# A change to a kernel

A Trainium2 kernel in raw Bass. Each change is traced through the code before it is run; then its result is given, and at the end why.

## The inputs

From the reference program:

~~~python
kernel_name = 'mk_perceiver_d2_seqx_r4_c86b9d'
~~~

The reference program's inputs, by name, type and shape:

~~~text
x: float32 [32, 64, 256]
ctx_768: float32 [32, 256, 192]
mask_BxS2_bk0: bool [32, 256]
L0_xattn_W_q: float32 [256, 512]
L0_xattn_W_k: float32 [192, 512]
L0_xattn_W_v: float32 [192, 512]
L0_xattn_W_o: float32 [512, 256]
L0_xattn_b_o: float32 [256]
L0_attn_wq: float32 [256, 256]
L0_attn_wk_a: float32 [64, 256]
L0_attn_wk_b: float32 [256, 64]
L0_attn_wv_a: float32 [64, 256]
L0_attn_wv_b: float32 [256, 64]
L0_attn_wo: float32 [256, 256]
L0_ffn_weight: float32 [256, 256]
L0_ffn_ln_gamma: float32 [256]
L0_ffn_ln_beta: float32 [256]
L1_xattn_Wq: float32 [256, 256]
L1_xattn_bq: float32 [256]
L1_xattn_Wk: float32 [256, 192]
L1_xattn_bk: float32 [256]
L1_xattn_Wv: float32 [256, 192]
L1_xattn_bv: float32 [256]
L1_xattn_Wo: float32 [256, 256]
L1_xattn_bo: float32 [256]
L1_attn_ln_scale: float32 [256]
L1_attn_ln_bias: float32 [256]
L1_attn_W_hidden: float32 [256, 1024]
L1_attn_b_hidden: float32 [1024]
L1_attn_W_qk: float32 [256, 128]
L1_attn_b_qk: float32 [128]
L1_attn_os_weight: float32 [2, 128]
L1_attn_os_bias: float32 [2, 128]
L1_attn_W_out: float32 [512, 256]
L1_attn_b_out: float32 [256]
L1_ffn_router_w: float32 [160, 256]
L1_ffn_expert_bias: float32 [160]
L1_ffn_w_gate: float32 [160, 128, 256]
L1_ffn_w_down: float32 [160, 256, 128]
L1_ffn_w_gate_shared: float32 [128, 256]
L1_ffn_w_down_shared: float32 [256, 128]
~~~

## The kernel

This version passes the check below. Parts that the changes do not touch are left out, as marked.

~~~python
from contextlib import ExitStack
from math import sqrt
import numpy as np
import concourse.bass as bass
from concourse import mybir
F32 = mybir.dt.float32
I32 = mybir.dt.int32
U32 = mybir.dt.uint32
U8 = mybir.dt.uint8
ALU = mybir.AluOpType
ACT = mybir.ActivationFunctionType
AX = mybir.AxisListType
P = 128
BATCHES, SEQ, DIM = 32, 64, 256
CTX, CDIM = 256, 192
TILES = BATCHES * SEQ // P
H0, D0 = 8, 64
H1, D1 = 16, 16
TOKENS = BATCHES * SEQ
EXPERTS, TOPK, INTER = 160, 8, 128
PAGE = 64
SLOTS = 32
DEEP = SLOTS // 8
PAIRS = TOKENS * TOPK
TURNS = -(-((PAIRS + EXPERTS * (PAGE - 1)) // PAGE) // SLOTS)
PAGES = SLOTS * TURNS
BLOCKS = PAGES // 2
DOUBLES = BLOCKS // 2
UNITS = DOUBLES // 2
AT_SP = 2
ROWS = PAGES * PAGE
CHUNKS = -(-PAGES // P)
PAGE_BITS = 9
NEAR = 4
WIDE = 272
NEG = -3.4028234663852886e38
# ... lines 37 to 50 left out
    "clearing": (84.50, 107.19, 129.01, 149.72, 172.86, 196.87, 220.23, 242.04, 267.16, 289.64, 311.89, 332.60, 355.74, 379.31, 402.89, 424.70),
    "half1": (54.97, 57.84, 58.06, 58.72, 59.38, 60.48, 62.03),
    "project": (59.60, 59.82, 62.47, 62.91, 65.11, 66.21, 66.65, 67.09, 67.97, 69.08),
    "prepare": (68.19, 70.18, 70.40, 73.04, 75.03, 75.25),
    "keys_values": (357.94, 431.75, 436.82, 438.58, 441.45, 442.10, 442.11, 446.96, 461.28, 505.13),
    "contexts": (-117.99, 28.75, 30.08),
    "contexts_out": (29.86, 31.40, 34.26),
}
ORDER2 = {
    "keys_values": (-42.97, 143.67, 151.25, 161.85, 162.60, 166.38, 166.39, 173.20, 177.37, 180.02),
    "stage_c": (114.52, 117.55, 127.77, 129.67, 132.32, 132.70, 137.62, 139.13, 139.89, 142.92, 147.84),
    "scores0": (180.40,),
    "softmax2": (181.53, 186.46, 213.71, 216.36),
    "softmax1": (180.78, 184.94, 191.00, 197.81),
    "softmax0": (179.26, 184.56, 204.63, 209.93),
    "softmax3": (182.29, 193.65, 201.22, 208.41),
    "mix": (189.48, 212.96, 220.53, 223.94, 227.72, 229.61, 231.51, 231.89, 238.70),
    "softmax4": (196.30, 199.71, 218.26, 219.01),
    "scores1": (192.51,),
    "softmax5": (197.43, 205.38, 207.28, 212.20),
    "softmax7": (200.84, 209.55, 214.85, 224.69),
    "softmax6": (205.76, 217.12, 222.04, 228.10),
    "stage_e": (236.81, 253.84, 259.14, 262.55, 270.12, 271.64, 274.29, 275.80, 276.56, 276.94, 278.45, 278.83, 279.21, 281.86, 282.62, 283.37, 284.13, 286.40, 287.92, 288.30, 290.19, 292.84, 293.97, 295.11, 303.44),
    "stage_f": (300.79, 301.55, 302.30, 304.20, 305.71, 307.23, 311.01, 316.69, 320.48, 322.37, 332.59, 339.41, 343.95, 346.60, 352.28, 376.51, 377.64, 388.62, 391.27, 410.58),
    "count_pages": (333.73,),
    "common_in": (963.70, 1108.32, 1171.92, 1185.18, 1357.43, 1441.86, 1506.98, 1604.65),
    "order_pages": (1289.67, 1305.95, 1428.23, 1450.95, 1555.44, 1588.75, 1761.77),
    "common_turn": (1123.84, 1140.50, 1153.75, 1198.05, 1293.83, 1305.19, 1328.28, 1356.68),
    "common_up": (1135.58, 1151.48, 1276.42, 1326.01, 1338.13, 1352.13, 1481.23, 1489.18),
    "common_down": (1189.72, 1215.84, 1371.44, 1418.39, 1491.45, 1532.34, 1620.55, 1625.48),
    "common_out": (1199.18, 1316.55, 1327.15, 1449.43, 1463.44, 1477.83, 1636.08, 1782.97),
}
class Chain:
    def __init__(self, nc, ctx, eng, name):
        self.eng, self.sem, self.n = eng, ctx.enter_context(nc.semaphore(name)), 0
    def link(self, ins):
        self.n += 1
        ins.then_inc(self.sem, 1)
        self.eng.wait_ge(self.sem, self.n)
    def reset(self):
        if self.n:
            self.eng.sem_clear(self.sem)
        self.n = 0
def constants():
    ident = np.eye(P, dtype=np.float32)
    inv = 1.0 / 10000.0 ** (np.arange(0, D1, 2, dtype=np.float32) / D1)
    ang = np.arange(H1, dtype=np.float32)[:, None] * inv[None, :].astype(np.float32)
    rope = np.stack([np.cos(ang), np.sin(ang)]).astype(np.float32).reshape(1, 2 * P)
    return {
        "c_ident": ident, "c_head": (np.arange(P)[:, None] // D1 % 2 == np.arange(2)[None, :]).astype(np.float32), "c_rope": rope,
        "c_half": (np.arange(P)[:, None] // 64 == np.arange(2)[None, :]).astype(np.float32).repeat(D1, axis=1),
        "c_tri": np.triu(np.ones((P, P), np.float32), 1),
        "c_ones": np.ones((P, P), np.float32),
# ... lines 104 to 109 left out
def bc(ap, axis, n):
    shape = list(ap.shape)
    shape[axis] = n
    return ap.broadcast_to(shape)
def phase2_weights(a, sb):
    loads = []
    def const(dst, src):
        loads.append((dst, src))
    def weights(name, rows, cols, p=P):
        w = sb(name, [p, rows // p, cols])
        const(w[:, :, :], a[name].rearrange("(c p) n -> p c n", p=p))
        return w
    def spread(name, n):
        w = sb(name, [P, n])
        const(w[:, :], bc(a[name].rearrange("(a n) -> a n", a=1), 0, P))
        return w
    def column(name, n):
        w = sb(name, [P, n])
        const(w[:, :], a[name])
        return w
    wf = weights("wf", DIM, DIM)
    wqd, wod = weights("wqd", DIM, DIM), weights("wod", DIM, DIM)
# ... lines 132 to 150 left out
    tern = sb("tern", [P, 2, DIM])
    return (tern, wf, wqd, wod, wka, wkb, wva, wvb, bqd, bkd, bvd, bod, lns, lnb, wh, bh, bg, wqk, bqk, osw, osb, wout, bout,
            wgs, wds, wr, be, tri, ones, owner, page, pairs, half), loads
class Turns:
    def __init__(self, nc, sem, name, plan):
        self.name, self.plan = name, plan
        self.sem = {e: sem(f"{name}_{e}") for e in ("pe", "dve", "act", "pool")}
        self.per, self.at = plan.get(name, ({e: 0 for e in self.sem}, {}))
        self.n, self.seen = {}, {}
    def done(self, i, e, ins, event):
        n = self.n.setdefault(i, {k: 0 for k in self.sem})
        n[e] += 1
        assert self.at.get(event, (e, n[e])) == (e, n[e]) and not any(v[e] for k, v in self.n.items() if k > i), (self.name, event, i)
        self.seen[event] = (e, n[e])
        self.plan[self.name] = (n, self.seen)
        ins.then_inc(self.sem[e], 1)
    def wait(self, eng, events, i):
        if i >= 0:
            e, k = max(self.at.get(event, ("pe", 1)) for event in ([events] if isinstance(events, str) else events))
            eng.wait_ge(self.sem[e], i * self.per[e] + k)
def weave(parts, order):
    due = []
    for start, name, part in parts:
        next(part)
        due.append([start + order[name][0], len(due), start, part, 0, order[name]])
    while due:
        due.sort()
        first = due[0]
        if next(first[3], due) is due:
            due.remove(first)
        else:
            first[4] += 1
            first[0] = max(first[0], first[2] + first[5][first[4]])
def later_keys(nc, a, G, D, bank, cT, kT, vv, weights, s_ctx):
    pe, act, sp = nc.tensor, nc.scalar, nc.sync
    wka, wkb, wva, wvb, bkd = weights
    def keys_values(i, banks_free=None):
        z = i % 2
        yield
        G.wait(sp, "v3", i - 2)
        sp.dma_start(cT[z][:, :, :], a["ctx2"][i]).then_inc(s_ctx[z], 16)
        yield
        pe.wait_ge(s_ctx[z], (i // 2 + 1) * 16)
        if i == 0:
            banks_free()
        for m in range(2):
            D.wait(pe, f"e{4 + m}", i - 1)
            pe.matmul(bank[m][:, :], wka[:, 0, m * P:(m + 1) * P], cT[z][:, 0, :], start=True, stop=False)
        yield
        for m in range(2):
            r = slice(64 * m, 64 * m + 64)
            G.done(i, "pe", pe.matmul(bank[m][:, :], wkb[r, 0, m * P:(m + 1) * P], cT[z][r, 1, :], start=False, stop=True), f"k{m}")
        for m in range(2):
            yield
            G.wait(act, f"k{m}", i)
            D.wait(act, "s1", i - 2)
            G.done(i, "act", act.activation(kT[z][:, m, :], bank[m][:, :], ACT.Identity, bias=bkd[:, m:m + 1]), f"k{m}e")
        yield
        for m in range(2):
            D.wait(pe, f"e{6 + m}", i - 1)
        for t in range(2):
            yield
            cols = slice(t * DIM, (t + 1) * DIM)
            for m in range(2):
                q = 2 * m + t
                pe.matmul(bank[2 + m][:, cols], cT[z][:, 0, q * P:(q + 1) * P], wva[:, 0, :], start=True, stop=False)
            for m in range(2):
                q, r = 2 * m + t, slice(64 * m, 64 * m + 64)
                G.done(i, "pe", pe.matmul(bank[2 + m][:, cols], cT[z][r, 1, q * P:(q + 1) * P], wvb[r, 0, :], start=False, stop=True), f"v{q}")
        for m in range(2):
            yield
            G.wait(act, f"v{2 * m + 1}", i)
            D.wait(act, "pv", i - 2)
            G.done(i, "act", act.copy(vv[z][:, 2 * m:2 * m + 2, :], bank[2 + m][:, :].rearrange("p (c n) -> p c n", c=2)), f"v{m}e")
    return keys_values
def phase2(nc, a, turns, keys_values, routes, rings, sem, bank, X, XN, ident, small, dchain, pool_waits, resident, kT, vv, qs, qb, bg2, sc):
    tops, rates, spots, table, xs_d, xf_d = routes
    ex, pT, xw, slot_id, w, xgT, (hidden, h), s_rows, s_table, s_w = rings
    pe, dve, act, pool, sp = nc.tensor, nc.vector, nc.scalar, nc.gpsimd, nc.sync
    ph = ExitStack()
    with ph:
        def sb(name, shape, dt=F32):
            return ph.enter_context(nc.sbuf_tensor(name, shape, dt))
        def pair(name, shape, dt=F32):
            return [sb(f"{name}{z}", shape, dt) for z in range(2)]
        (tern, wf, wqd, wod, wka, wkb, wva, wvb, bqd, bkd, bvd, bod, lns, lnb, wh, bh, bg, wqk, bqk, osw, osb, wout, bout,
         wgs, wds, wr, be, tri, ones, owner, page, pairs, half) = resident
# ... lines 238 to 270 left out
        before = pair("before", [P, EXPERTS])
        more = sb("more", [P, EXPERTS])
        need = sb("need", [P, EXPERTS])
        grown = sb("grown", [P, 2, EXPERTS])
        ends = pair("ends", [P, 1 + EXPERTS])
        room, lift, origin = sb("room", [P, EXPERTS]), sb("lift", [P, EXPERTS]), sb("origin", [P, EXPERTS])
# ... lines 277 to 312 left out
        C, D, E, F, R, G = turns
        V, W, Y = (Count(nc, sem, n) for n in ("common_turn", "common_up", "common_down"))
        def halves(b):
            return b[:, 0:2 * P].rearrange("p (c n) -> p c n", c=2)
        def mean_var(S, i, st, x, name, scale=1.0, shift=1e-5):
            link(dve.bn_stats(st[:, 0:6], x))
            link(dve.bn_aggr(st[:, 6:8], st[:, 0:6]))
            S.done(i, "dve", dve.tensor_scalar(st[:, 8:9], st[:, 7:8], scale, shift, ALU.mult, ALU.add), name)
        def power(st):
            return pool.tensor_tensor(st[:, 9:10], st[:, 8:9], small[:, 0:1], ALU.pow)
        def stage_c(i):
            z = i % 2
# ... lines 325 to 332 left out
            C.wait(dve, "yc", i - 1)
            C.done(i, "dve", dve.tensor_scalar(xqT[:, :, :], halves(bank[4]), sc[:, 5:6], sc[:, 6:7], ALU.min, ALU.max), "xqTe")
            yield
            C.wait(pe, "xqTe", i)
# ... lines 337 to 397 left out
        def softmax(i, u):
# ... lines 399 to 415 left out
            elif u == 0:
                D.wait(pe, "norm", i - 1)
                C.wait(pe, "qx", min(i + 1, TILES - 1))
            else:
                E.wait(pe, "x4", i - 1)
            for q in range(4):
                last = pe.transpose(bk[:, q * P:(q + 1) * P], ex[:, u, q * P:(q + 1) * P], ident[:, :])
            D.done(i, "pe", last, f"pT{u}")
            yield
            eng, en, copy = (dve, "dve", dve.tensor_copy) if u == 6 else (act, "act", act.copy)
            D.wait(eng, f"pT{u}", i)
            D.wait(eng, "pv", i - 1)
            D.done(i, en, copy(pT[:, u, :], bk[:, :]), f"pT{u}e")
        def mix(i):
# ... lines 430 to 453 left out
            for m in range(2):
                for b in range(2):
                    at = (2 * m + b) * P
                    for kc in range(2):
                        q = 2 * b + kc
                        for hp in range(4):
                            u = 4 * m + hp
                            last = pe.matmul(bank[4][32 * hp:32 * hp + 32, at:at + P], vv[z][:, q, 32 * u:32 * u + 32],
                                             pT[:, u, q * P:(q + 1) * P], start=(kc == 0), stop=(kc == 1))
            D.done(i, "pe", last, "pv")
            yield
            D.wait(act, "recT", i)
            D.wait(act, "norm", i - 1)
            D.done(i, "act", act.copy(recT[:, :], bank[5][:, :]), "recTe")
            yield
            D.wait(dve, "pv", i)
            D.wait(dve, "recTe", i)
            D.done(i, "dve", dve.tensor_tensor(both[:, :], bank[4][:, :], recT[:, :], ALU.mult), "norm")
# ... lines 472 to 483 left out
        def stage_e(j):
# ... lines 485 to 591 left out
            E.wait(dve, "av", j)
            E.wait(dve, "yo", j - 1)
            E.done(j, "dve", dve.scalar_tensor_tensor(out=og[:, :], in0=bank[6][:, :], scalar=0.25, in1=gu[:, :, :].rearrange("p c n -> p (c n)"), op0=ALU.mult, op1=ALU.mult), "og")
            yield
            E.wait(pe, "og", j)
            for c in range(4):
                last = pe.matmul(bank[6][:, 0:DIM], og[:, c * P:(c + 1) * P], wout[:, c, :], start=(c == 0), stop=(c == 3))
            E.done(j, "pe", last, "yo")
            yield
            E.wait(dve, "yo", j)
            E.wait(dve, "xbE", j)
            E.done(j, "dve", dve.tensor_tensor(X[:, j, :], bank[6][:, 0:DIM], xbE[:, :], ALU.add), "x5")
# ... lines 604 to 620 left out
            E.done(j, "pool", pool.tensor_copy(xw[z][:, :, DIM:DIM + 1].bitcast(U32).rearrange("p k o -> p (k o)"),
                                               pairs[:, j * TOPK:(j + 1) * TOPK]), "xw")
        def grow(j):
            R.wait(pool, "spot", j)
            R.wait(pool, "ids", j - 1)
            pool.tensor_scalar(grown[:, 0, :], need[:, :], float(PAGE), None, ALU.mult)
            step(pool.tensor_tensor(grown[:, 1, :], more[:, :], fresh[:, 1, :], ALU.mult))
            pool.tensor_tensor(room[:, :], room[:, :], grown[:, 0, :], ALU.add)
            pool.tensor_tensor(lift[:, :], lift[:, :], grown[:, 0, :], ALU.add)
            R.done(j, "pool", pool.tensor_tensor(origin[:, :], origin[:, :], grown[:, 1, :], ALU.add), "grown")
        def stage_f(j):
            z = j % 2
# ... lines 633 to 678 left out
            R.wait(dve, "rank", j)
            R.wait(dve, "grown", j - 1)
            dve.tensor_copy(ends[z][:, 0:1], ends[1 - z][:, EXPERTS:EXPERTS + 1])
            link(dve.tensor_tensor(gap, after, room[:, :], ALU.subtract))
            link(dve.tensor_scalar(more[:, :], gap, 0.0, None, ALU.is_gt))
            link(dve.scalar_tensor_tensor(out=need[:, :], in0=gap, scalar=float(PAGE), in1=more[:, :], op0=ALU.is_gt, op1=ALU.add))
            link(dve.tensor_tensor_scan(ends[z][:, 1:], ones_e[:, :], need[:, :], ends[1 - z][:, EXPERTS:EXPERTS + 1], ALU.mult, ALU.add))
            link(dve.scalar_tensor_tensor(out=fresh[:, 0, :], in0=ends[z][:, 0:EXPERTS], scalar=float(PAGE), in1=lift[:, :], op0=ALU.mult, op1=ALU.subtract))
            dve.tensor_tensor(late[:, :], rank, room[:, :], ALU.is_ge)
            link(dve.tensor_tensor(fresh[:, 1, :], fresh[:, 0, :], origin[:, :], ALU.subtract))
            dve.tensor_tensor(spot[:, 0, :], rank, origin[:, :], ALU.add)
            R.done(j, "dve", dve.tensor_tensor(spot[:, 1, :], late[:, :], fresh[:, 1, :], ALU.mult), "spot")
            yield
            R.wait(dve, "spot", j)
            link(dve.tensor_tensor(spot[:, 0, :], spot[:, 0, :], spot[:, 1, :], ALU.add))
            link(dve.tensor_tensor(spots[:, j, :], spot[:, 0, :], sel[:, :], ALU.mult))
            link(dve.max(tops[:, j, :], spots[:, j, :]))
            if j >= 2:
                dve.wait_ge(s_rows[z], j // 2 * 16 * TOPK)
            R.done(j, "dve", dve.tensor_scalar(slot_id[z][:, :], tops[:, j, :], 1.0, None, ALU.subtract), "ids")
            yield
            if j < TILES - 1:
                grow(j)
            E.wait(pool, "xw", j)
            for k in range(TOPK):
                yield
                R.wait(pool, "ids", j)
                pool.indirect_dma_start(out=xs_d, out_offset=bass.IndirectOffsetOnAxis(ap=slot_id[z][:, k:k + 1], axis=0),
                                        in_=xw[z][:, k, :], in_offset=None, bounds_check=last_row, oob_is_err=False).then_inc(s_rows[z], 16)
            if j == TILES - 1:
                grow(j)
        def count_pages(j):
            yield
            few, many = P * TOPK * j // PAGE, (P * TOPK * (j + 1) + EXPERTS * (PAGE - 1)) // PAGE
            unsure = [c for c in range(CHUNKS) if P * (c + 1) > few and P * c < many]
            for n, c in enumerate(unsure):
                last = dve.scalar_tensor_tensor(out=(late[:, :], spot[:, 0, :])[n % 2], in0=ends[j % 2][:, 1:], scalar=page[:, c:c + 1],
                                                in1=owner[:, :] if j < TILES - 1 else ones_e[:, :], op0=ALU.is_le, op1=ALU.mult, accum_out=counts[:, c, j:j + 1])
                if n % 2 and c < unsure[-1]:
                    link(last)
            R.done(j, "dve", last, "counted")
            R.wait(dve, "counted", j)
        def order_pages():
            ranks, onehot = expert, [buf[:, 0:PAGES] for buf in (th[:, :], hid[:, :], og[:, :], gt[:, :, :].rearrange("p c n -> p (c n)"))]
            numbers, row, junk = recT[:, 0:PAGES], gu[:, :, :].rearrange("p c n -> p (c n)")[:, 0:PAGES], [buf[:, 0:PAGES] for buf in (both[:, :], qk[:, :, :].rearrange("p c n -> p (c n)"))]
            words = [buf.bitcast(I32)[0:1, 0:PAGES] for buf in (recT[:, :], both[:, :], th[:, :])]
            yield
            D.wait(sp, "norm", TILES - 1)
            sp.dma_start(numbers, bc(a["c_pages"], 0, P)).then_inc(s_ids, 16)
            yield
            R.wait(dve, "counted", TILES - 1)
            link(dve.tensor_reduce(keys[:, 0, :], counts[:, :, :], AX.X, ALU.add))
            dve.scalar_tensor_tensor(out=keys[:, 1, :], in0=keys[:, 0, :], scalar=float(1 << PAGE_BITS), in1=page[:, :], op0=ALU.mult, op1=ALU.add).then_inc(s_sort, 1)
            yield
            pe.wait_ge(s_sort, 1)
            R.wait(pe, "spot", TILES - 1)
            for c in range(CHUNKS):
# ... lines 736 to 743 left out
                last = dve.scalar_tensor_tensor(out=junk[c % 2], in0=row, scalar=keys[:, 1, c:c + 1], in1=bc(ones_e[:, 0:1], 1, PAGES), op0=ALU.is_lt, op1=ALU.mult,
                                                accum_out=ranks[:, c:c + 1])
                if c % 2:
                    link(last)
                    for k in (c - 1, c):
                        dve.tensor_scalar(onehot[k], numbers, ranks[:, k:k + 1], None, ALU.is_equal).then_inc(s_sort, 1)
            yield
            for c in range(CHUNKS):
                pe.wait_ge(s_sort, 2 + c)
                last = pe.matmul(bank[7][0:1, 0:PAGES], keys[:, 1, c:c + 1], onehot[c], start=(c == 0), stop=(c == CHUNKS - 1))
            last.then_inc(s_pages, 1)
            yield
            key, owners, same = words
            dve.wait_ge(s_rows[0], 16 * TOPK * TILES // 2)
            by_slot = lambda v: v.rearrange("o (u k t) -> o u k t", u=DEEP, k=8)
            unit_major = lambda v: v.rearrange("o (t u k) -> o u k t", u=DEEP, k=8)
            dve.wait_ge(s_pages, 2)
            link(dve.tensor_copy(key, bank[7][0:1, 0:PAGES]))
            link(dve.tensor_scalar(owners, key, PAGE_BITS, None, ALU.logical_shift_right))
            link(dve.tensor_tensor(same[:, 1:], owners[:, 1:], owners[:, 0:PAGES - 1], ALU.is_equal))
            link(dve.scalar_tensor_tensor(out=same[:, 1:], in0=same[:, 1:], scalar=1000.0, in1=owners[:, 1:], op0=ALU.mult, op1=ALU.add))
            own, old, at_rows = (by_slot(v) for v in (owners, same, key))
            dve.tensor_copy(unit_major(table[0])[:, :, :, 0:1], own[:, :, :, 0:1])
            dve.tensor_copy(unit_major(table[0])[:, :, :, 1:], old[:, :, :, 1:])
            last = dve.tensor_scalar(unit_major(table[1]), at_rows, (1 << PAGE_BITS) - 1, None, ALU.bitwise_and)
            last.then_inc(s_table, 1)
            yield
            sp.wait_ge(s_table, 1)
            E.wait(sp, "yo", TILES - 1)
            D.wait(sp, "pv", TILES - 1)
            load_weights(nc, a, load_numbers(nc, mybir.EngineType.SP, table[0], 0, 8), 0, w, s_w)
        def common_in():
            for n in range(TILES // 2):
                yield
                if n == 0:
                    D.wait(sp, [f"pT{u}" for u in range(8)], TILES - 1)
                V.wait(sp, "pe", n - 3)
                for z in range(2):
                    sp.wait_ge(s_xf[z], (n + 1) * 16)
                sp.dma_start(ex[:, 5 + n % 3, :].rearrange("p (g n) -> p g n", g=2), xf_d.rearrange("(q g p) n -> q p g n", g=2, p=P)[n]).then_inc(s_common[n % 3], 16)
        def common_turn():
            for n in range(TILES // 2):
                yield
                if n == 0:
                    D.wait(pe, [f"e{u}" for u in range(4, 8)], TILES - 1)
                pe.wait_ge(s_common[n % 3], (n // 3 + 1) * 16)
                V.wait(pe, "act", n - 2)
                for z in range(2):
                    for c in range(2):
                        last = pe.transpose(bank[n % 2][:, c * DIM + z * P:c * DIM + (z + 1) * P], ex[:, 5 + n % 3, z * DIM + c * P:z * DIM + (c + 1) * P], ident[:, :])
                V.done("pe", last)
                V.wait(act, "pe", n)
                W.wait(act, "pe", n - 2)
                V.done("act", act.copy(ex[:, n % 2, :], bank[n % 2][:, :]))
        def common_up():
            for n in range(TILES // 2):
                yield
                V.wait(pe, "act", n)
                W.wait(pe, "act", n - 2)
                for c in range(2):
                    last = pe.matmul(bank[2 + n % 2][:, 0:DIM], wgs[:, c, :], ex[:, n % 2, c * DIM:(c + 1) * DIM], start=(c == 0), stop=(c == 1))
                W.done("pe", last)
                W.wait(act, "pe", n)
                Y.wait(act, "pe", n - 2)
                W.done("act", act.activation(ex[:, 4, n % 2 * DIM:n % 2 * DIM + DIM], bank[2 + n % 2][:, 0:DIM], ACT.Silu))
        def common_down():
            for n in range(TILES // 2):
                yield
                if n == 0:
                    D.wait(pe, "norm", TILES - 1)
                    E.wait(pe, ("x4", "x5"), TILES - 1)
                W.wait(pe, "act", n)
                Y.wait(pe, "dve", n - 3)
                for z in range(2):
                    at = n % 2 * DIM + z * P
                    last = pe.matmul(bank[4 + n % 3][:, z * DIM:(z + 1) * DIM], ex[:, 4, at:at + P], wds[:, 0, :], start=True, stop=True)
                Y.done("pe", last)
        def common_out():
            for n in range(TILES // 2):
                yield
                Y.wait(dve, "pe", n)
                Y.done("dve", dve.tensor_tensor(X[:, 2 * n:2 * n + 2, :], bank[4 + n % 3][:, :].rearrange("p (g n) -> p g n", g=2), X[:, 2 * n:2 * n + 2, :], ALU.add))
        parts = [(0.0, p.__name__, p()) for p in (order_pages, common_in, common_turn, common_up, common_down, common_out)]
        for i in range(TILES):
            at = i * PERIOD2
            parts += [(at, f"scores{m}", scores(i, m)) for m in range(2)] + [(at, f"softmax{u}", softmax(i, u)) for u in range(8)]
            if i:
                parts.append((at, "keys_values", keys_values(i)))
            parts += [(at, p.__name__, p(i)) for p in (stage_c, mix, stage_e, stage_f, count_pages)]
        weave(parts, ORDER2)
        dchain.reset()
        pool_waits.reset()
    nc.all_engine_barrier()
class Count:
    def __init__(self, nc, sem, name):
        self.sem = {e: sem(f"{name}_{e}") for e in ("pe", "dve", "act")}
    def done(self, e, ins):
        ins.then_inc(self.sem[e], 1)
    def wait(self, eng, e, b):
        if b >= 0:
            eng.wait_ge(self.sem[e], b + 1)
def load_numbers(nc, engine, words, m, n):
    return nc.values_load_multi_w_load_instructions(words[0:1, 8 * m:8 * m + n], engines=[engine])[1]
def load_weights(nc, a, which, m, w, s_w):
    for k in range(8):
        nc.sync.dma_start(w[m % DEEP * 8 + k], a["wexp"][bass.ds(which[k], 1)].rearrange("a p n -> (a p) n"),
                          bounds_check="skip_entire_dma").then_inc(s_w[m % DEEP], 16)
def experts(nc, a, sem, bank, ident, table, xs_d, y_d, X, tops, rates, spots, wts, spare, rings, dchain, out):
    pe, dve, act, pool, sp = nc.tensor, nc.vector, nc.scalar, nc.gpsimd, nc.sync
    FLIP, DOWN, AHEAD, WEIGHED = 1, 2, 4, 12
    FETCHED, RESULTS, HELD = 16, 6, 2
    ex, pT, xw, slot_id, w, xgT, (hidden, h), s_rows, s_table, s_w = rings
    ph = ExitStack()
    with ph:
        xg = ph.enter_context(nc.sbuf_tensor("xg", [P, FETCHED, 2, WIDE], F32))
        y = ph.enter_context(nc.sbuf_tensor("y", [P, RESULTS, 2, DIM], F32))
        zw = ph.enter_context(nc.sbuf_tensor("zw", [P, TILES, TOPK], F32))
        total = ph.enter_context(nc.sbuf_tensor("total", [P, 4, TILES], F32))
        junk = ph.enter_context(nc.sbuf_tensor("junk", [P, 2, EXPERTS], F32))
        s_g = [sem(f"s_g{z}") for z in range(FETCHED)]
        s_y = [sem(f"s_y{z}") for z in range(RESULTS)]
        s_wts, s_diag = sem("s_wts"), sem("s_diag")
        last_pair = pool.to_reg(PAIRS - 1)
        pages = xs_d.rearrange("(q p) n -> q p n", p=PAGE)
        link = dchain.link
        T, U, V, D = (Count(nc, sem, n) for n in ("turn", "up", "flip", "down"))
        sums = "ddp" * 5 + "p"
        diags = [t for t in range(TILES) if sums[t] == "p"]
        diag = [buf[:, n * P:(n + 1) * P] for buf in spare for n in range(8)]
        def room_for(queue, m):
            for gone in range(2 * m - FETCHED, 2 * m + 2 - FETCHED):
                if gone >= 0:
                    queue.wait_ge(s_y[gone % RESULTS], (gone // RESULTS + 1) * 32)
                    T.wait(queue, "pe", gone)
        def fetch(queue, m, g, half, page):
            queue.dma_start(xg[half * PAGE:(half + 1) * PAGE, (2 * m + g // 2) % FETCHED, g % 2, :], pages[bass.ds(page, 1)].rearrange("a p n -> (a p) n"),
                            bounds_check="skip_entire_dma").then_inc(s_g[m % (FETCHED // 2)], 16)
        def rows_sp(m):
            page = load_numbers(nc, mybir.EngineType.SP, table[1], m, 4)
            room_for(sp, m)
            for k in range(AT_SP):
                fetch(sp, m, k // 2, k % 2, page[k])
        def load(m):
            which = load_numbers(nc, mybir.EngineType.SP, table[0], m, 8)
            D.wait(sp, "pe", 2 * (m - DEEP) + 1)
            load_weights(nc, a, which, m, w, s_w)
        def rows_act(m):
            page = load_numbers(nc, mybir.EngineType.Activation, table[1], m, 8)
            room_for(act, m)
            for k in range(AT_SP, 8):
                fetch(act, m, k // 2, k % 2, page[k])
        def turn(m):
            pe.wait_ge(s_g[m % (FETCHED // 2)], (m // (FETCHED // 2) + 1) * 128)
            for d in (2 * m, 2 * m + 1):
                bk = bank[d % 2]
                T.wait(pe, "dve", d - 2)
                for c in range(2):
                    for g in range(2):
                        last = pe.transpose(bk[:, (2 * c + g) * P:(2 * c + g + 1) * P], xg[:, d % FETCHED, g, c * P:(c + 1) * P], ident[:, :])
                T.done("pe", last)
                T.wait(dve, "pe", d)
                U.wait(dve, "pe", m - HELD)
                T.done("dve", dve.tensor_copy(xgT[d % 4], bk[:, :]))
        def up(m):
            bk = bank[2 + m % 2]
            pe.wait_ge(s_w[m % DEEP], (m // DEEP + 1) * 128)
            T.wait(pe, "dve", 2 * m + 1)
            U.wait(pe, "act", m - 2)
            for g in range(4):
                for c in range(2):
                    for half in range(2):
                        at = (2 * c + g % 2) * P + half * PAGE
                        last = pe.matmul(bk[half * PAGE:(half + 1) * PAGE, g * P:(g + 1) * P], xgT[(2 * m + g // 2) % 4][:, at:at + PAGE],
                                         w[m % DEEP * 8 + 2 * g + half][:, c * P:(c + 1) * P], start=(c == 0), stop=(c == 1))
            U.done("pe", last)
            U.wait(act, "pe", m)
            V.wait(act, "pe", m - HELD)
            U.done("act", act.activation(hidden[m % HELD], bk[:, :], ACT.Silu))
        def flip(m):
            bk = bank[4 + m % 2]
            U.wait(pe, "act", m)
            V.wait(pe, "dve", m - 2)
            for g in range(4):
                last = pe.transpose(bk[:, g * P:(g + 1) * P], hidden[m % HELD][:, g * P:(g + 1) * P], ident[:, :])
            V.done("pe", last)
            V.wait(dve, "pe", m)
            D.wait(dve, "pe", 2 * (m - HELD) + 1)
            V.done("dve", dve.tensor_copy(h[m % HELD], bk[:, :]))
# ... lines 932 to 951 left out
        def weigh(b):
            t, k = divmod(b, WEIGHED)
            if t >= TILES:
                return
            if k == 0:
                link(dve.tensor_scalar(rates[:, t, :], rates[:, t, :], -3.0e38, None, ALU.max))
            if k < TOPK:
                last = dve.scalar_tensor_tensor(out=junk[:, k % 2, :], in0=spots[:, t, :], scalar=tops[:, t, k:k + 1], in1=rates[:, t, :],
                                                op0=ALU.is_equal, op1=ALU.mult, accum_out=zw[:, t, k:k + 1])
                if k % 2:
                    link(last)
                if (t, k) == (TILES - 1, TOPK - 1):
                    link(dve.reciprocal(zw[:, :, :], zw[:, :, :]))
                    link(dve.tensor_reduce(total[:, 0, :], zw[:, :, :], AX.X, ALU.add))
                    link(dve.tensor_scalar(total[:, 1, :], total[:, 0, :], -1.0, 1e-9, ALU.mult, ALU.add))
                    link(dve.reciprocal(total[:, 2, :], total[:, 1, :]))
                    link(dve.tensor_scalar(total[:, 3, :], total[:, 2, :], -2.5, None, ALU.mult))
                    dve.tensor_tensor(wts[:, :, :], zw[:, :, :], bc(total[:, 3, :].rearrange("p (t o) -> p t o", o=1), 2, TOPK),
                                      ALU.mult).then_inc(s_wts, 1)
        def spread(n):
            if n == 0:
                act.wait_ge(s_wts, 1)
                D.wait(act, "pe", DOUBLES - 1)
            t, k = diags[n // TOPK], n % TOPK
            act.activation(diag[n], ident[:, :], ACT.Copy, scale=wts[:, t, k:k + 1]).then_inc(s_diag, 1)
        for z in range(2):
            sp.wait_ge(s_rows[z], 16 * TOPK * TILES // 2)
            act.wait_ge(s_rows[z], 16 * TOPK * TILES // 2)
        for m in range(2):
            rows_act(m)
        for m in range(2):
            rows_sp(m)
        for m in range(1, UNITS):
            load(m)
            if m + 1 < UNITS:
                rows_sp(m + 1)
        for m in range(UNITS + DOWN):
            if m < UNITS:
                turn(m)
            if DOWN <= m:
                down(m - DOWN)
            if FLIP <= m < UNITS + FLIP:
                flip(m - FLIP)
            if m < UNITS:
                up(m)
                for n in range(min(2 * m + 2, m + AHEAD), min(2 * m + 4, m + 1 + AHEAD, UNITS)):
                    rows_act(n)
                for b in range(4 * m, 4 * m + 4):
                    weigh(b)
        g = [xg[:, 4 * z:4 * z + 4, :, :].rearrange("p d g n -> p (d g n)")[:, 0:TOPK * DIM] for z in range(4)]
        g += [buf[:, 4 * z:4 * z + 4, :].rearrange("p u n -> p (u n)") for buf in (ex, pT) for z in range(2)]
        RING = len(g)
        g = [v.rearrange("p (k n) -> p k n", k=TOPK) for v in g]
        s_row, used = s_w, [TURNS * 128] * DEEP + [0] * (RING - DEEP)
        s_sum = [sem(f"s_sum{z}") for z in range(2)]
        s_mix, s_copy, s_late, s_joined = sem("s_mix"), sem("s_copy"), sem("s_late_rows"), sem("s_joined")
        mine = y_d.rearrange("(t p k) n -> t p k n", t=TILES, p=P)
        outs = out.rearrange("(t p) n -> t p n", p=P)
        place = {t: sums[:t].count(sums[t]) for t in range(TILES)}
        for queue in (sp, act):
            for n in range(RESULTS):
                queue.wait_ge(s_y[n], 32 * ((DOUBLES - n - 1) // RESULTS + 1))
        for t in range(TILES):
            gone = t - RING
            if gone >= 0:
                if sums[gone] == "p":
                    sp.wait_ge(s_mix, place[gone] + 1)
                else:
                    sp.wait_ge(s_sum[place[gone] % 2], (place[gone] // 2 + 1) * TOPK)
            queue = act if t < RING and t % 2 else sp
            if t < TILES - 1:
                queue.dma_start(g[t % RING], mine[t]).then_inc(s_row[t % RING], 16)
            else:
                queue.dma_start(g[t % RING][:, 0:TOPK // 2, :], mine[t][:, 0:TOPK // 2, :]).then_inc(s_row[t % RING], 16)
                queue.dma_start(g[t % RING][:, TOPK // 2:TOPK, :], mine[t][:, TOPK // 2:TOPK, :]).then_inc(s_late, 16)
        for n in range(len(diag)):
            spread(n)
        for t in diags:
# ... lines 1030 to 1034 left out
            pe.wait_ge(s_row[t % RING], used[t % RING] + (t // RING + 1) * 16)
            mine_k = TOPK // 2 if t == TILES - 1 else TOPK
            for k in range(mine_k):
                last = pe.matmul(bk[:, 0:DIM], diag[n * TOPK + k], g[t % RING][:, k, :], start=False, stop=(k == mine_k - 1))
            last.then_inc(s_mix, 1)
        pairs = [t for t in range(TILES) if sums[t] == "d"]
        for i in range(0, len(pairs), 2):
            for k in range(TOPK):
                for z in range(2):
                    t = pairs[i + z]
                    if k == 0:
# ... lines 1046 to 1048 left out
                        prev = X[:, t, :]
                    else:
                        dve.wait_ge(s_sum[z], i // 2 * TOPK + k)
                        prev = y[:, z, (k - 1) % 2, :]
                    into = X[:, t, :] if k == TOPK - 1 else y[:, z, k % 2, :]
                    dve.scalar_tensor_tensor(out=into, in0=g[t % RING][:, k, :], scalar=wts[:, t, k:k + 1], in1=prev,
                                             op0=ALU.mult, op1=ALU.add).then_inc(s_sum[z], 1)
# ... lines 1056 to 1066 left out
        for t in range(TILES):
# ... lines 1068 to 1070 left out
            elif sums[t] == "p":
                act.wait_ge(s_mix, n + 1)
                act.copy(X[:, t, :], bank[n % 4][:, 0:DIM]).then_inc(s_copy, 1)
                act.wait_ge(s_copy, n + 1)
            else:
                act.wait_ge(s_sum[n % 2], (n // 2 + 1) * TOPK)
            act.dma_start(outs[t], X[:, t, :]).then_inc(s_out, 16)
        sp.wait_ge(s_out, 16 * TILES)
def phase1_weights(a, sb):
    groups = {"k": [], "q": [], "m": [], "v": [], "o": []}
    def load(group, name, shape, dst, src):
        buf = sb(name, shape)
        groups[group].append((dst(buf), src))
        return buf
    whole = lambda w: w[:, :]
    wka = load("k", "wk0a", [P, 512], whole, a["wk0a"])
# ... lines 1087 to 1105 left out
    rope = load("o", "rope", [P, 2 * P], whole, bc(a["c_rope"], 0, P))
    return (wka, wkb, wq, bo, mk, wva, wvb, wo, wraw, wlb, wla, wos, gam, bet, rope, pTB), groups
def phase1(nc, a, plan, keys_values, sem, bank, X, XN, ident, head, small, dchain, resident, loads, prepared, sc, amaxes, xs_d):
    pe, dve, act, pool, sp = nc.tensor, nc.vector, nc.scalar, nc.gpsimd, nc.sync
    ph = ExitStack()
    with ph:
        def sb(name, shape, dt=F32):
            return ph.enter_context(nc.sbuf_tensor(name, shape, dt))
        def pair(name, shape, dt=F32):
            return [sb(f"{name}{z}", shape, dt) for z in range(2)]
        (wka, wkb, wq, bo, mk, wva, wvb, wo, wraw, wlb, wla, wos, gam, bet, rope, pTB), groups = phase1_weights(a, sb)
        tern, wf, wod = resident[0], resident[1], resident[3]
# ... lines 1118 to 1161 left out
        def fetch(queue, group):
            for dst, src in groups[group]:
                queue.dma_start(dst, src).then_inc(s_group[group], 16)
        def fetched(eng, group):
            eng.wait_ge(s_group[group], 16 * len(groups[group]))
# ... lines 1167 to 1177 left out
        K, Q, A, N, B = (Turns(nc, sem, n, plan) for n in ("K", "Q", "A", "N", "B"))
        def mean_var(S, i, st, x, name, scale=1.0, shift=1e-5):
            link(dve.bn_stats(st[:, 0:6], x))
            link(dve.bn_aggr(st[:, 6:8], st[:, 0:6]))
            S.done(i, "dve", dve.tensor_scalar(st[:, 8:9], st[:, 7:8], scale, shift, ALU.mult, ALU.add), name)
        def power(st):
            return pool.tensor_tensor(st[:, 9:10], st[:, 8:9], small[:, 0:1], ALU.pow)
        def keys(i):
            z = i % 2
# ... lines 1187 to 1215 left out
        def keys_out(i):
            z = i % 2
            for m in range(4):
                yield
                K.wait(act, f"k{m}", i)
                A.wait(act, "s1", i - 2)
                K.done(i, "act", act.copy(kT[z][:, m, :], bank[m][:, :]), f"k{m}e")
        def contexts(i):
# ... lines 1224 to 1231 left out
            for b in range(2):
                if i < TILES - 1:
                    K.wait(pe, f"k{b}e", i + 1)
                else:
                    A.wait(pe, f"t{b}", i)
                for c in range(2):
# ... lines 1238 to 1241 left out
            if i < TILES - 1:
                K.wait(pe, "k2e", i + 1)
            else:
                A.wait(pe, "t2", i)
            for b in range(2):
# ... lines 1247 to 1253 left out
        def contexts_out(i):
            for q in range(3):
                yield
                eng, en, copy = ((act, "act", act.copy), (dve, "dve", dve.tensor_copy))[q % 2]
                N.wait(eng, ("c0", "c1", "cx")[q], i)
                N.wait(eng, "o", i - 1)
                N.done(i, en, copy(cx[:, q, :], bank[q][:, :]), f"c{q}e")
# ... lines 1261 to 1310 left out
        def unit(i, j):
# ... lines 1312 to 1320 left out
            for n in range(2):
                h = 4 * (j // 2) + 2 * n + j % 2
                last = dve.tensor_tensor_reduce(sm[:, j, n, :], bank[j][:, 256 * n:256 * n + 256], mb[:, :], -0.125, -NEG, ALU.add, ALU.min,
                                                nm[:, h:h + 1])
            A.done(i, "dve", last, f"t{j}")
# ... lines 1326 to 1334 left out
            if j == 0:
                Q.wait(pe, "qT", min(i + 1, TILES - 1))
                N.wait(pe, "norm0", i - 1)
            elif j == 1:
                N.wait(pe, "x1", i - 1)
            else:
                A.wait(pe, f"pT{j - 2}e", i)
            for n in range(2):
# ... lines 1343 to 1426 left out
        def latent(i):
# ... lines 1428 to 1489 left out
            B.wait(dve, "v", i)
            B.wait(dve, "pv", i - 1)
            for h in range(2):
                r = slice(64 * h, 64 * h + 64)
# ... lines 1494 to 1496 left out
        def half(i, f):
# ... lines 1498 to 1533 left out
            B.wait(act, f"pT{f}", i)
            B.wait(act, "pv", i - 1)
            B.done(i, "act", act.copy(pTB[:, 4 * f:4 * f + 4, :], bank[6 + f][:, :].rearrange("p (n q) -> p n q", n=4)), f"pT{f}e")
        def project(i):
# ... lines 1538 to 1550 left out
            for m in range(2):
                for b in range(2):
                    for c in range(4):
                        u, n = 4 * m + c, 4 * (c // 2) + 2 * (c % 2) + m
                        last = pe.matmul(bank[6][32 * c:32 * c + 32, P * m + 64 * b:P * m + 64 * b + 64], vx[:, b, u, :],
                                         pTB[:, n, 64 * b:64 * b + 64], start=True, stop=True)
            B.done(i, "pe", last, "pv")
            B.wait(pe, "recx", i)
            for m in range(2):
# ... lines 1560 to 1565 left out
            yield
            B.wait(dve, "pv", i)
            B.wait(dve, "recTe", i)
            B.wait(dve, "yp", i - 1)
# ... lines 1570 to 1590 left out
        def clearing():
            for i in range(TILES):
                yield
                if i == 0:
                    act.wait_ge(s_setup, 5)
                act.dma_start(spaces[i], bc(zeros[:, :].rearrange("p (q m) -> p q m", q=1), 1, ROWS // TOKENS)).then_inc(s_clear, 16)
# ... lines 1597 to 1648 left out
        def banks_free():
            A.wait(pe, "t3", TILES - 1)
            for q in range(3):
                N.wait(pe, f"c{q}e", TILES - 1)
# ... lines 1653 to 1664 left out
def program(nc, a, out, plan):
    ctx = ExitStack()
    with ctx:
        dve, pool = nc.vector, nc.gpsimd
        def sb(name, shape, dt=F32):
            return ctx.enter_context(nc.sbuf_tensor(name, shape, dt))
        bank = [ctx.enter_context(nc.psum_tensor(f"bank{k}", [P, 512], F32)) for k in range(8)]
        def sem(name):
            return ctx.enter_context(nc.semaphore(name))
        X = sb("X", [P, TILES, DIM])
        XN = sb("XN", [P, TILES, DIM])
# ... lines 1676 to 1682 left out
        xs_d = nc.dram_tensor("xs_d", (ROWS, WIDE), F32, kind="Internal").ap()
        xf_d = nc.dram_tensor("xf_d", (TOKENS, DIM), F32, kind="Internal").ap()
        y_d = nc.dram_tensor("y_d", (PAIRS, DIM), F32, kind="Internal").ap()
# ... lines 1686 to 1700 left out
        slot_id = [sb(f"slot_id{z}", [P, TOPK], U32) for z in range(2)]
        table = [buf.bitcast(I32)[0:1, 0:PAGES] for buf in (xw[0][:, :, :].rearrange("p k n -> p (k n)")[:, 512 * 3:], tern[:, :, :].rearrange("p c n -> p (c n)"))]
        wf, wh, wout, wqd, wod = resident[1], resident[14], resident[21], resident[2], resident[3]
        flat = lambda buf: buf.rearrange("p m n -> p (m n)")
# ... lines 1705 to 1710 left out
        hidden, h = ([ex[:, at + z, :] for z in range(2)] for at in (4, 6))
        rings = (ex, pT, xw, slot_id, w, xgT, (hidden, h), [sem(f"s_rows_stored{z}") for z in range(2)], sem("s_table"), [sem(f"s_w{z}") for z in range(8)])
        phase2(nc, a, turns, keys_values, (tops, rates, spots, table, xs_d, xf_d), rings, sem, bank, X, XN, ident, small, dchain, pool_waits, resident,
               kT, vv, *prepared[0:3], sc)
        experts(nc, a, sem, bank, ident, table, xs_d, y_d, X, tops, rates, spots, wts, spare, rings, dchain, out)
def lay_out(i):
    c = np.ascontiguousarray
# ... lines 1718 to 1750 left out
    d.update(constants())
    return d
def kernel(**inputs):
    import concourse.bacc as bacc
    from concourse.bass_utils import run_bass_kernel_spmd
    arrays = lay_out(inputs)
    plan = {}
    for _ in range(2):
        nc = bacc.Bacc("TRN2", target_bir_lowering=False, num_devices=1)
        a = {n: nc.dram_tensor(f"in_{n}", v.shape, mybir.dt.from_np(v.dtype), kind="ExternalInput").ap() for n, v in arrays.items()}
        out = nc.dram_tensor("out", (TOKENS, DIM), F32, kind="ExternalOutput").ap()
        program(nc, a, out, plan)
    r = run_bass_kernel_spmd(nc, [{f"in_{n}": v for n, v in arrays.items()}], core_ids=[0])
    return r.results[0]["out"].reshape(BATCHES, SEQ, DIM)
~~~

## The check

Each version is built for the chip and then run in the instruction-level simulator with its race detector on. The run must end, and the outputs must be finite and agree with the reference within bounds. A version can fail by a data race, a semaphore race, a deadlock, NaN or inf, wrong values, a read of memory that it has not written, or a refusal by the build. The simulator fills memory that was never written with NaN and refuses most reads of bytes that still belong to an earlier tile.

## Change 1, to the kernel above

~~~diff
--- before.py
+++ after.py
@@ -74,7 +74,7 @@
     "stage_f": (300.79, 301.55, 302.30, 304.20, 305.71, 307.23, 311.01, 316.69, 320.48, 322.37, 332.59, 339.41, 343.95, 346.60, 352.28, 376.51, 377.64, 388.62, 391.27, 410.58),
     "count_pages": (333.73,),
     "common_in": (963.70, 1108.32, 1171.92, 1185.18, 1357.43, 1441.86, 1506.98, 1604.65),
-    "order_pages": (1289.67, 1305.95, 1428.23, 1450.95, 1555.44, 1588.75, 1761.77),
+    "order_pages": (1289.67, 1305.95, 1428.23, 1450.95, 1555.44, 1588.75),
     "common_turn": (1123.84, 1140.50, 1153.75, 1198.05, 1293.83, 1305.19, 1328.28, 1356.68),
     "common_up": (1135.58, 1151.48, 1276.42, 1326.01, 1338.13, 1352.13, 1481.23, 1489.18),
     "common_down": (1189.72, 1215.84, 1371.44, 1418.39, 1491.45, 1532.34, 1620.55, 1625.48),
@@ -706,7 +706,7 @@
                 pool.indirect_dma_start(out=xs_d, out_offset=bass.IndirectOffsetOnAxis(ap=slot_id[z][:, k:k + 1], axis=0),
                                         in_=xw[z][:, k, :], in_offset=None, bounds_check=last_row, oob_is_err=False).then_inc(s_rows[z], 16)
             if j == TILES - 1:
-                grow(j)
+                R.done(j, "pool", pool.memset(grown[:, 0, 0:1], 0.0), "grown")
         def count_pages(j):
             yield
             few, many = P * TOPK * j // PAGE, (P * TOPK * (j + 1) + EXPERTS * (PAGE - 1)) // PAGE
@@ -767,11 +767,6 @@
             dve.tensor_copy(unit_major(table[0])[:, :, :, 1:], old[:, :, :, 1:])
             last = dve.tensor_scalar(unit_major(table[1]), at_rows, (1 << PAGE_BITS) - 1, None, ALU.bitwise_and)
             last.then_inc(s_table, 1)
-            yield
-            sp.wait_ge(s_table, 1)
-            E.wait(sp, "yo", TILES - 1)
-            D.wait(sp, "pv", TILES - 1)
-            load_weights(nc, a, load_numbers(nc, mybir.EngineType.SP, table[0], 0, 8), 0, w, s_w)
         def common_in():
             for n in range(TILES // 2):
                 yield
@@ -831,6 +826,7 @@
                 parts.append((at, "keys_values", keys_values(i)))
             parts += [(at, p.__name__, p(i)) for p in (stage_c, mix, stage_e, stage_f, count_pages)]
         weave(parts, ORDER2)
+        sp.wait_ge(s_table, 1)
         dchain.reset()
         pool_waits.reset()
     nc.all_engine_barrier()
@@ -850,7 +846,7 @@
                           bounds_check="skip_entire_dma").then_inc(s_w[m % DEEP], 16)
 def experts(nc, a, sem, bank, ident, table, xs_d, y_d, X, tops, rates, spots, wts, spare, rings, dchain, out):
     pe, dve, act, pool, sp = nc.tensor, nc.vector, nc.scalar, nc.gpsimd, nc.sync
-    FLIP, DOWN, AHEAD, WEIGHED = 1, 2, 4, 12
+    FLIP, DOWN, AHEAD, WEIGHED, EARLY = 1, 2, 4, 12, 3
     FETCHED, RESULTS, HELD = 16, 6, 2
     ex, pT, xw, slot_id, w, xgT, (hidden, h), s_rows, s_table, s_w = rings
     ph = ExitStack()
@@ -878,10 +874,12 @@
         def fetch(queue, m, g, half, page):
             queue.dma_start(xg[half * PAGE:(half + 1) * PAGE, (2 * m + g // 2) % FETCHED, g % 2, :], pages[bass.ds(page, 1)].rearrange("a p n -> (a p) n"),
                             bounds_check="skip_entire_dma").then_inc(s_g[m % (FETCHED // 2)], 16)
+        def at_sp(m):
+            return 4 if m < EARLY else AT_SP
         def rows_sp(m):
             page = load_numbers(nc, mybir.EngineType.SP, table[1], m, 4)
             room_for(sp, m)
-            for k in range(AT_SP):
+            for k in range(at_sp(m)):
                 fetch(sp, m, k // 2, k % 2, page[k])
         def load(m):
             which = load_numbers(nc, mybir.EngineType.SP, table[0], m, 8)
@@ -890,7 +888,7 @@
         def rows_act(m):
             page = load_numbers(nc, mybir.EngineType.Activation, table[1], m, 8)
             room_for(act, m)
-            for k in range(AT_SP, 8):
+            for k in range(at_sp(m), 8):
                 fetch(act, m, k // 2, k % 2, page[k])
         def turn(m):
             pe.wait_ge(s_g[m % (FETCHED // 2)], (m // (FETCHED // 2) + 1) * 128)
@@ -977,11 +975,10 @@
         for z in range(2):
             sp.wait_ge(s_rows[z], 16 * TOPK * TILES // 2)
             act.wait_ge(s_rows[z], 16 * TOPK * TILES // 2)
-        for m in range(2):
+        for m in range(EARLY):
             rows_act(m)
-        for m in range(2):
-            rows_sp(m)
-        for m in range(1, UNITS):
+        rows_sp(0)
+        for m in range(UNITS):
             load(m)
             if m + 1 < UNITS:
                 rows_sp(m + 1)
@@ -994,7 +991,7 @@
                 flip(m - FLIP)
             if m < UNITS:
                 up(m)
-                for n in range(min(2 * m + 2, m + AHEAD), min(2 * m + 4, m + 1 + AHEAD, UNITS)):
+                for n in range(min(2 * m + EARLY, m + AHEAD), min(2 * m + 2 + EARLY, m + 1 + AHEAD, UNITS)):
                     rows_act(n)
                 for b in range(4 * m, 4 * m + 4):
                     weigh(b)
~~~

### Trace

1. The hunks in order.
 - `ORDER2["order_pages"]` loses its seventh number.
 - In `stage_f`, the last tile's `grow(j)` becomes `pool.memset(grown[:, 0, 0:1], 0.0)` with the `"grown"` done.
 - `order_pages` loses its final segment: one yield, three sp waits, and the load of `w[0..7]` that increments `s_w[0]`.
 - `sp.wait_ge(s_table, 1)` follows `weave`.
 - `EARLY = 3` is added. `at_sp(m)` splits the eight fetches of a unit (`xg`, `s_g`) between the sp and act queues.
 - The opening order becomes `rows_act(0..2)`, `rows_sp(0)`, then `load(m)` from m = 0. The later `rows_act` range is shifted.

2. Does `weave` run out of numbers? It reads `first[5][first[4]]` after each resumed yield, so with Y yields the largest index is Y-1. The old list had 7 entries and worked, so Y was at most 7. One yield is gone, so Y is at most 6 and the largest index is 5. Six entries suffice, whatever the left-out lines 736 to 743 contain.

3. Does the memset keep the bookkeeping of `Turns`? `done` asserts that `"grown"` is always the same count on the same engine, and `plan` takes the counts of the last call. `stage_f` for j = 15 still calls `R.done(j, "pool", ..., "grown")` once, at the same place after the scatter loop. The count and event position are therefore equal to those of the old `grow(15)`.

4. Is the memset ordered against `grow(14)`, now that its waits on `"spot"` and `"ids"` are gone? `grow(14)` writes `grown[:, 0, :]` and reads it into `room` and `lift`. Its last instruction signals `"grown"` of 14. For tile 15, dve runs `R.wait(dve, "grown", j - 1)` before computing `spot`, and `"ids"` of 15 follows. Pool runs `R.wait(pool, "ids", j)` before each indirect DMA of tile 15, ahead of the memset. The chain grown 14, spot 15, ids 15, memset is closed. The memset also reads nothing. The operand is a [128, 1] fp32 SBUF slice, legal on pool.

5. Does any reader need the last update of `room`, `lift` or `origin`? In the printed lines their readers are `stage_f` of the next tile and `grow` itself. No tile 16 exists. `count_pages(15)` reads `ends`, `page` and `ones_e`; `order_pages` reads `counts` and `keys`. `experts` is not passed these buffers. The left-out part of `order_pages` cannot be inspected. The dve scratch `late` and `spot` are written by `count_pages`, and the memset touches neither. No printed value changes.

6. Waits lost with the removed segment: `s_table >= 1`, `E "yo"` of 15 and `D "pv"` of 15, all on sp. The first returns directly after `weave`, in front of `nc.all_engine_barrier()`. `table[0]` and `table[1]` are written by dve, and the increment is on the last of those writes. Sp waits for it, and act passes the barrier only after sp does, so act's read of `table[1]` in `rows_act(0)` is ordered as well.

7. The other two held back the load of `w[0..7]` while it was issued inside phase 2. The load is now in `experts`, after the barrier. Can a phase-2 reader still be running? `yo` of 15 is waited for by dve in `E.wait(dve, "yo", j)`, and `pv` of 15 by dve in `D.wait(dve, "pv", i)`. Both waits precede dve's arrival at the barrier. The aliases of `w` are in left-out lines, but the two events that guarded this load are observed before the barrier.

8. Does unit 0 get exactly one load? `load(0)` loads `words[0:8]`, and `D.wait(sp, "pe", 2 * (0 - 4) + 1)` has argument -7, so it is skipped. `load_weights` adds 8 × 16 = 128 to `s_w[0]`, and `up(0)` waits for 128. PAGES: 26464 // 64 gives 413, then 13 turns, 416 pages, 104 doubles, 52 units. Slot 0 serves m = 0, 4, ..., 48: 13 loads, 1664 = `TURNS * 128`, the value in `used`. The later `s_row` waits still agree.

9. Fetch counts. For m = 0, 1, 2 sp does k = 0..3 and act k = 4..7: 8 × 16 = 128. For m = 3 onward sp does 0..1 and act 2..7: again 128. `turn(m)` waits for multiples of 128 on `s_g[m % 8]`. `rows_sp` loads four numbers, so `page[3]` exists; `rows_act` loads eight. The destinations are determined by k alone: k = 2, 3 use g index 1, half 0 and 1, now from sp for early units. Each (m, k) is written once.

10. Is each unit fetched once on act? Opening: 0, 1, 2. At m = 0: `range(min(3, 4), min(5, 5, 52))` is 3, 4. At m = 1: `range(5, 6)` is 5. At m = 2: `range(min(7, 6), min(9, 7, 52))` is 6. At m = 20: 24. At m = 47: 51. At m = 48: `range(52, 52)` is empty. No gap, no repeat.

11. On sp: `rows_sp(0)`, `load(0)`, `rows_sp(1)`, `load(1)`, up to `rows_sp(51)`, `load(51)`. At m = 51 the guard `m + 1 < UNITS` stops. Each occurs once.

12. Could the new order deadlock? The first wait of sp inside a load is at m = 4, for `D` pe index 1, from `down(0)`. PE reaches `down(0)` after `turn(0)`, `up(0)` and `turn(1)`, needing sp rows 0 and 1, weights 0, act rows 0 and 1. All are issued earlier. Unit 8 rows reuse `xg` slots 0 and 1: `room_for` waits on gone 0 and 1. Act issues unit 8 after `up(4)`, when PE has passed `down(3)`, as in the former order. Units 3 and 4, issued earlier or in another place, have negative `gone` and need no room.

13. Could the early fetches read unfinished `xs_d` rows? Both queues still wait for `s_rows[z] >= 16 * 8 * 8 = 1024` before any fetch. Those are full DMA counts, which by the Trainium skill's DMA page is the value that proves data landed.

14. Registers: the opening order on sp interleaves 4 and 8 loaded numbers rather than 4, 4, 8, so live ranges do not grow. Act holds one unit's numbers at a time. `EARLY` is bound before `at_sp` is called, and `sp` and `s_table` are bound in `phase2`.

15. Weighing: the riskiest new access is the first weight load into `w[0..7]` without its two private waits. It is closed by `nc.all_engine_barrier()` together with dve's own waits on `yo` and `pv`. The memset is closed by `R.wait(pool, "ids", j)`. Counts, ranges and semaphore totals agree. What remains is only the unseen lines, so the forecast is a pass.

Verdict before the run: it passes the check (chance of passing: 90 in 100).

### Result

The version passed the check. It also gave the right result on a Trainium2 chip.

## Why change 1 passed

A near version failed with a data race:

~~~text
RaceCondition: Single-core race (core 0)
READ(before1) without proper synchronization with prior op WRITE(before1) which is Pool instruction #155, but this READ is only synchronized with Pool instructions through #154.
Prior Instruction I-8369 :  PL TensorTensor wait:S[R_pe]>=1 out=[dt.float32@before1_set:[[160, 128], [1, 160]]] in=[dt.float32@before0_set:[[160, 128], [1, 160]], dt.float32@sel_set:[[160, 128], [1, 160]]] op=AluOpType.add  update:S[R_pool]++1
[cut]
~~~

From that version to this one:

~~~diff
--- before.py
+++ after.py
@@ -706,4 +706,6 @@
                 pool.indirect_dma_start(out=xs_d, out_offset=bass.IndirectOffsetOnAxis(ap=slot_id[z][:, k:k + 1], axis=0),
                                         in_=xw[z][:, k, :], in_offset=None, bounds_check=last_row, oob_is_err=False).then_inc(s_rows[z], 16)
+            if j == TILES - 1:
+                R.done(j, "pool", pool.memset(grown[:, 0, 0:1], 0.0), "grown")
         def count_pages(j):
             yield
@@ -766,5 +768,4 @@
             last = dve.tensor_scalar(unit_major(table[1]), at_rows, (1 << PAGE_BITS) - 1, None, ALU.bitwise_and)
             last.then_inc(s_table, 1)
-            sp.wait_ge(s_table, 1)
         def common_in():
             for n in range(TILES // 2):
@@ -826,4 +827,5 @@
             parts += [(at, p.__name__, p(i)) for p in (stage_c, mix, stage_e, stage_f, count_pages)]
         weave(parts, ORDER2)
+        sp.wait_ge(s_table, 1)
         dchain.reset()
         pool_waits.reset()
~~~

The easiest break was dropping the last tile's `grow(j)`. `Turns.done` stores `self.plan[self.name] = (n, self.seen)` at each call, where `n` is the count of the tile just signalled. The counts left by tile 15 become `per` for the second build, and every wait asks for `i * self.per[e] + k`. The rule comes from the code: the last tile must make as many increments per engine as each other tile.

The memset carries `R.done(j, "pool", ..., "grown")` for tile 15, so `per["pool"]` in `R` keeps its value. The update of `room`, `lift` and `origin` has no printed reader after tile 15, and `R.wait(pool, "ids", j)` orders the memset after `grow(14)`.

The near version lacked that statement. Tile 15 then made one `R` pool increment fewer, so each wait on a pool event of tile i came out i too low. The message fits: a read of `before1` is synchronized through Pool #154, while the write, with `update:S[R_pool]++1`, is #155. The write waits for `S[R_pe]>=1` and goes to `before1`, so it is tile 1's, whose count came out one too low; the printed message does not name the reader's engine. The assert in `Turns.done` checks an event's count within its tile and that no later tile has signalled on that engine, never a tile's total, so it stayed silent. The load of `w[0..7]`, moved behind `nc.all_engine_barrier()`, shows no fault in the run.

The trace in hindsight. The forecast was right. Step 3 decided it: `plan` "takes the counts of the last call", and the memset keeps tile 15's `"grown"` increment. It did not spell out that a missing increment would lower the waits of other tiles, which the near version shows. Step 12 is false in two places, though its conclusion holds. With `DOWN = 2`, PE reaches `down(0)` in iteration 2, after `up(1)` and `turn(2)` as well, so it also needs weights 1 and the rows of unit 2, all issued before the wait in `load(4)`. After `up(4)` PE has passed `down(2)`, not `down(3)`; that is still past `down(0)`. The conclusions of the other steps hold on the printed lines. Recounted: 416 pages, 52 units, 13 loads and 1664 for slot 0, and 128 per unit on `s_g`. Step 5 leaned on left-out parts of `order_pages`, step 7 on left-out aliases of `w`, and step 14 on a guess about register allocation. The pass settles the first two for the checker and the build question of the third; the correct chip result agrees.

To carry over. When an instruction is removed from only the last iteration, check whether its semaphore increment feeds a per-iteration count taken from that iteration. Here one missing increment at tile 15 lowers the waits of earlier tiles.
